# A change to a kernel

A Trainium2 kernel in raw Bass. Each change is traced through the code before it is run; then its result is given, and at the end why.

## The inputs

From the reference program:

~~~python
kernel_name = 'mk_vit_tower_cls_d2_tok_img256_r4_2bd8d9'
~~~

The reference program's inputs, by name, type and shape:

~~~text
x: float32 [4, 64, 64, 64]
cls_tok: float32 [1, 1, 64]
L0_tok_norm_w: float32 [64]
L0_tok_norm_b: float32 [64]
L0_tok_fc_w: float32 [1, 64]
L0_tok_fc_b: float32 [1]
L0_attn_Wqkv: float32 [64, 1536]
L0_attn_bqkv: float32 [1536]
L0_attn_W0: float32 [512, 64]
L0_attn_b0: float32 [64]
L0_ffn_ln1_w: float32 [64]
L0_ffn_ln2_w: float32 [64]
L0_ffn_wq: float32 [64, 64]
L0_ffn_wk: float32 [32, 64]
L0_ffn_wv: float32 [32, 64]
L0_ffn_wo: float32 [64, 64]
L0_ffn_router_w: float32 [8, 64]
L0_ffn_w1: float32 [8, 170, 64]
L0_ffn_w2: float32 [8, 64, 170]
L0_ffn_w3: float32 [8, 170, 64]
L1_attn_eig_vals: float32 [24]
L1_attn_eig_vecs: float32 [512, 24]
L1_attn_m_u: float32 [64, 64, 3]
L1_attn_m_phi: float32 [1536, 64]
L1_attn_m_y: float32 [64, 2, 64]
L1_ffn_w1s: float32 [255, 64]
L1_ffn_b1s: float32 [255]
L1_ffn_w2s: float32 [255, 64, 64]
L1_ffn_b2s: float32 [255, 64]
~~~

## The kernel

This version passes the check below. Parts that the changes do not touch are left out, as marked.

~~~python
from contextlib import ExitStack
import numpy as np
import concourse.bass as bass
from concourse import mybir
ALU = mybir.AluOpType
ACT = mybir.ActivationFunctionType
AX = mybir.AxisListType
F32 = mybir.dt.float32
I32 = mybir.dt.int32
U32 = mybir.dt.uint32
BF16 = mybir.dt.bfloat16
B, D, N = 4, 64, 2049
NTOK = 4096
# ... lines 14 to 21 left out
    before = (p[:, None] < p[None, :]) * 1.0
# ... lines 23 to 27 left out
    return np.concatenate(panels, axis=1).astype(np.float32)
EYE, MEAN64, ONES32, BEFORE, ONES, IOTA, CAUSAL, CAUSAL_T = range(8)
class Chain:
    def __init__(self, eng, sem):
        self.eng, self.sem, self.n = eng, sem, 0
# ... lines 33 to 36 left out
class Room:
# ... lines 38 to 43 left out
    def sb(self, name, shape, dt=F32):
        return self.ctx.enter_context(self.nc.sbuf_tensor(f"{self.stage}_{name}", shape, dt))
    def ps(self, name, shape, dt=F32):
        return self.ctx.enter_context(self.nc.psum_tensor(f"{self.stage}_{name}", shape, dt))
    def sem(self, name):
        self.sems.append(self.nc.alloc_semaphore(f"{self.stage}_{name}"))
        return self.sems[-1]
def stage_select(nc, x, cls_tok, norm_w, norm_b, fc_w, fc_b, consts, h_out, padded):
    NB = NTOK // 128
    with ExitStack() as ctx:
        r = Room(nc, ctx, "sel")
        X = r.sb("X", [128, 2, NTOK])
# ... lines 56 to 59 left out
        C = r.sb("C", [128, 8 * 128])
        vec = r.sb("vec", [128, 8])
        G = r.sb("G", [128, 2])
        S = r.sb("S", [128, 128])
        RS = r.sb("RS", [128, 128])
        P = r.sb("P", [128, 128])
        J = r.sb("J", [128, 128])
# ... lines 67 to 71 left out
        LP = r.sb("LP", [128, 128])
        CN = r.sb("CN", [128, 128])
        EX = r.sb("EX", [128, 128])
        ZR = r.sb("ZR", [128, 128])
        OFF = r.sb("OFF", [1, 128], I32)
        col = r.sb("col", [128, 12])
        T = r.sb("T", [128, 1], I32)
# ... lines 79 to 82 left out
        row = r.sb("row", [1, 4])
# ... lines 84 to 88 left out
        pT = r.ps("pT", [128, 2, 512])
# ... lines 90 to 93 left out
        loaded = r.sem("loaded")
# ... lines 95 to 103 left out
        dch = r.sem("dch")
# ... lines 105 to 116 left out
        stored = r.sem("stored")
# ... lines 118 to 125 left out
        xv = x.rearrange("b d h w -> b d (h w)")
        NCH = 2 * NTOK // 512
        flat = lambda t: t[:, :, :].rearrange("p g n -> p (g n)")
        NLOAD = 16 * (4 + 1 + 10)
        with nc.Block() as block:
# ... lines 131 to 237 left out
            def _(dve):
# ... lines 239 to 296 left out
                def before_blocks(counts):
                    ch(nc.vector.tensor_copy(CN[:, :], counts))
                    for b in range(4):
                        q = slice(32 * b, 32 * b + 32)
                        last = nc.vector.tensor_tensor_scan(J[:, q], CN[:, q], ZR[:, q], 0.0, ALU.add, ALU.add)
# ... lines 302 to 316 left out
                for b in range(4):
                    last = nc.vector.tensor_scalar(OFF[0:1, 32 * b:32 * b + 32], EX[0:1, 32 * b:32 * b + 32],
# ... lines 319 to 332 left out
def stage_norm(nc, name, h_in, outs, consts, kinds, weights):
    NC = WN // CH
    PARTS = 3
    PW = 4 * CH
    with ExitStack() as ctx:
        r = Room(nc, ctx, name)
        T = [r.sb(f"T{k}", [128, WN]) for k in range(1 + len(kinds))]
# ... lines 340 to 345 left out
        loaded = [r.sem(f"loaded{j}") for j in range(PARTS)]
        small_loaded = r.sem("small_loaded")
        padded = r.sem("padded")
        summed = r.sem("summed")
# ... lines 350 to 354 left out
        stored = r.sem("stored")
        NL = 1 + 2 * len(weights)
        steps = [(k, c) for k in range(len(kinds)) for c in range(NC)]
        order = []
# ... lines 359 to 367 left out
        cols = [(PW * j, min(PW * (j + 1), 2 * N)) for j in range(PARTS)]
# ... lines 369 to 457 left out
def stage_attn(nc, h_in, xn, wqkv, bqkv, w0, b0, consts, h_out):
    HEADS, HP = 8, 4
    M3 = N // 3
    TT, NT = 121, 17
# ... lines 462 to 464 left out
    PAD = 128
    NTURN = B * HP
    with ExitStack() as ctx:
# ... lines 468 to 478 left out
        xv = r.sb("xv", [65, 2, PAD + M3 + PAD])
# ... lines 480 to 487 left out
        acc = r.sb("acc", [128, NT, 64])
# ... lines 489 to 491 left out
        C = r.sb("C", [128, 8 * 128])
# ... lines 493 to 502 left out
        at = r.sb("at", [128, 2 * NT])
# ... lines 504 to 508 left out
        S = {n: r.sem(n) for n in names}
        xsv = xn.rearrange("d (s b m) -> d s b m", s=3, b=B)
        hv = h_in.rearrange("d (b n) -> d b n", b=B)
        ov = h_out.rearrange("d (b n) -> d b n", b=B)
        eye = C[:, 128 * EYE:128 * EYE + 128]
        G = [(g, min(8, NT - g)) for g in range(0, NT, 8)]
# ... lines 515 to 522 left out
        TURN_AT = {50 + 5 * j: j for j in range(len(G))}
# ... lines 524 to 536 left out
        with nc.Block() as block:
# ... lines 538 to 618 left out
            def _(pe):
# ... lines 620 to 677 left out
                def turn_columns(b, j):
                    t0, nt = G[j]
                    if j == 0:
                        pe.wait_ge(S["gathered"], b * (3 * HP) + 3 * HP)
                    else:
                        pe.wait_ge(S["y_ready"], len(G) * b + j)
                    for t in range(t0, t0 + nt):
                        o = 512 * ((t - t0) // 4) + TT * ((t - t0) % 4)
                        ins = nc.tensor.matmul(pP[0:64, o:o + TT], acc[0:TT, t, :], eye[0:TT, 0:TT], start=True, stop=True)
                    ins.then_inc(S["turned"], 1)
                for turn in range(NTURN):
                    b, hp, par = turn // HP, turn % HP, turn % 2
                    pe.wait_ge(S["swapped"], 64 * (turn + 1))
                    for n in range(PER):
# ... lines 692 to 695 left out
                        lo, hi = (k, k2) if h == 0 else (k2, k)
# ... lines 697 to 711 left out
            def _(act):
# ... lines 713 to 722 left out
                def piece_out(turn, i):
                    hp, par, c = turn % HP, turn % 2, i // 2
                    cols = slice(M3 * c, M3 * c + M3)
# ... lines 726 to 774 left out
            def _(dve):
# ... lines 776 to 806 left out
                def add_residual(b, j):
# ... lines 808 to 813 left out
                    for bank, (c, m, w, o) in bank_runs(t0, nt):
                        cols = slice(3 * m + c, 3 * (m + w - 1) + c + 1, 3)
# ... lines 816 to 851 left out
def stage_gqa(nc, xl, xr, wq, wk, wv, wo, rope, consts, x_out):
    T, NT, HD, H, KV = QT_T, QT_N, 16, 4, 2
    NPAD = T * NT
    GR = [(g, min(4, NT - g)) for g in range(0, NT, 4)]
    NG = len(GR)
    with ExitStack() as ctx:
        r = Room(nc, ctx, "gqa")
        C = r.sb("C", [128, 8 * 128])
# ... lines 860 to 863 left out
        wT = r.sb("wT", [64, 128])
# ... lines 865 to 876 left out
        zero = r.sb("zero", [T, 1 + NG])
# ... lines 878 to 891 left out
        pT = r.ps("pT", [128, 2, 512])
# ... lines 893 to 896 left out
        S = {n: r.sem(n) for n in names}
# ... lines 898 to 914 left out
        with nc.Block() as block:
            @block.sync
            def _(sp):
                sp.sem_inc(S["stored"], 16)
# ... lines 919 to 975 left out
            def _(pe):
# ... lines 977 to 982 left out
                with pe.Fori(0, B) as b:
# ... lines 984 to 1035 left out
                    def values(n):
                        h, g, s, t0, k = P2[n]
                        acc = (h * NG + g) % 2
# ... lines 1039 to 1096 left out
            def _(act):
# ... lines 1098 to 1105 left out
                with act.Fori(0, B) as b:
# ... lines 1107 to 1126 left out
                    for n, (h, g, s, t0, k) in enumerate(P2):
                        act.wait_ge(S["scored_t"], len(P2) * b + n + 1)
                        if n >= 4:
                            act.wait_ge(S["summed"], len(P2) * b + n - 3)
                        nc.scalar.activation(PT[:, n % 4, 0:T * k], pS[0:T, n % 4, 0:T * k], ACT.Exp).then_inc(S["exped"], 1)
                    for g, (g0, k) in enumerate(GR):
# ... lines 1133 to 1135 left out
                        nc.scalar.copy(YF[:, g % 2, 0:T * k], pT[:, g % 2, 0:T * k]).then_inc(S["y_back_out"], 1)
            @block.vector
            def _(dve):
                dve.sem_inc(S["x_ready"], 1)
                dve.wait_ge(S["loaded"], 16 * 6)
                dve.wait_ge(S["init"], NI)
                DCH = 4 * NG + 5 * H + NG
                with dve.Fori(0, B) as b:
                    c = 0
                    def ch(ins):
                        nonlocal c
                        c += 1
                        ins.then_inc(S["dch"], 1)
                        dve.wait_ge(S["dch"], DCH * b + c)
                    for g, (g0, k) in enumerate(GR):
# ... lines 1151 to 1169 left out
                        nc.vector.tensor_tensor(pb[:, 2], R1[:, 0:k, :], pb[:, 1], ALU.subtract).then_inc(S["parted"], 1)
# ... lines 1171 to 1175 left out
                    def split_maxima(h):
# ... lines 1177 to 1182 left out
                        ch(nc.vector.tensor_tensor(nm[:, h, :], nr[:, h, :], tm[:, :, 1], ALU.subtract))
# ... lines 1184 to 1190 left out
                    def sums(h, g):
                        g0, k = GR[g]
                        dve.wait_ge(S["summed"], len(P2) * b + last_of[h, g] + 1)
# ... lines 1194 to 1212 left out
                    dve.wait_ge(S["stored"], 16 * b + 16)
                    def divide(g):
# ... lines 1215 to 1220 left out
                        for t in range(k):
                            ins = nc.vector.tensor_tensor(YK[:, g % 2, t, 0:64].rearrange("p (h d) -> p h d", h=H), pv[:, t, :, 0:16],
                                                          rec[:, g % 2, t, :].rearrange("p (h a) -> p h a", a=1).to_broadcast((T, H, 16)), ALU.mult)
                        ins.then_inc(S["y_scaled"], 1)
                    def add_input(g):
                        g0, k = GR[g]
                        dve.wait_ge(S["y_mixed"], NG * b + g + 1)
                        w = min(T * (g0 + k), N) - T * g0
                        nc.vector.tensor_tensor(XO[:, T * g0:T * g0 + w], pA[0:64, g % 2, 0:w], xlb[:, T * g0:T * g0 + w], ALU.add).then_inc(S["x_ready"], 1)
                    divide(0)
                    for g in range(1, NG):
                        divide(g)
                        add_input(g - 1)
                    add_input(NG - 1)
                    DC = c
                assert DC == 4 * NG + 5 * H + NG, DC
MT, MK = 121, 4
# ... lines 1238 to 1405 stand in the diff
                    c += 1
                    ins.then_inc(S["dch"], 1)
# ... lines 1408 to 1472 stand in the diff
    KG = 4
    NGR = K // KG
    BL = 128
    NI = (N + BL - 1) // BL
    SPAN = BL + TAPS
    VW = 768
    L, NCH = 17, 121
    LEVELS = 7
    NY = L * NCH
    WIN = [(o, min(512, N - o)) for o in range(0, N, 512)]
    UW = 2 + NI * BL
    with ExitStack() as ctx:
# ... lines 1485 to 1503 left out
        at = 5 * NP * KG * 128
# ... lines 1505 to 1508 left out
        pZ = r.ps("pZ", [128, 2, 512])
        pW = r.ps("pW", [128, 4, 512])
        pR = r.ps("pR", [128, 512])
        pQ = r.ps("pQ", [128, 512])
        names = ("loaded small_loaded init v_turned v_out v_stored nat_ready nat_turned nat_out root lam_ready mb_ready filters0 filters1 "
                 "z_ready z_out direct conv_ready added local_ready local_added response_ready response_out "
                 "ends_out powers_out powers_turned powers_natural powers_squared carried ends_added "
                 "full_ready full_added resid resid_added stored").split()
        S = {n: r.sem(n) for n in names}
        NW = NP * len(WIN)
        NLOAD, NSMALL = 4, 7
        uv, hv, ov = u, h_in, h_out
# ... lines 1521 to 1524 left out
        def backwards(ap):
            *outer, (one, cols) = [list(x) for x in ap.ap]
# ... lines 1527 to 1532 left out
        with nc.Block() as block:
            @block.sync
            def _(sp):
                sp.dma_start(eye[:, :], consts[:, 0:128]).then_inc(S["small_loaded"], 16)
                sp.dma_start(ev[:, :, :], eig_vecs.rearrange("(a p) k -> p a k", p=128)).then_inc(S["small_loaded"], 16)
                sp.dma_start(lam[:, 0, :], eig_vals.rearrange("(a k) -> a k", a=1).to_broadcast((128, K))).then_inc(S["small_loaded"], 16)
# ... lines 1539 to 1542 left out
                sp.wait_ge(S["init"], NINIT)
# ... lines 1544 to 1550 left out
                for g in range(NGR):
                    if g >= 2:
                        sp.wait_ge(S["conv_ready"], NW * (g - 1) + 1)
                    sp.dma_start(Hk[:, g % 2, :, :], bass.AP(vt, g * KG * VW, [[1, 128], [VW, KG], [1, SPAN]])).then_inc(S[f"filters{g % 2}"], 16)
                sp.wait_ge(S["conv_ready"], NW * NGR + 1)
                for half in range(2):
                    q = slice(64 * half, 64 * half + 64)
                    sp.dma_start(room[q, 0:NP * N], hv[:, 2 * half * N:(2 * half + 2) * N]).then_inc(S["resid"], 16)
                sp.wait_ge(S["full_added"], L)
                for half in range(2):
                    q = slice(64 * half, 64 * half + 64)
                    sp.dma_start(ov[:, 2 * half * N:(2 * half + 2) * N].rearrange("d (p n) -> d p n", p=NP), Y[q, :, 0:N]).then_inc(S["stored"], 16)
                sp.wait_ge(S["stored"], 32)
            @block.gpsimd
            def _(pool):
                n = 0
                def first(ins):
                    nonlocal n
                    n += 1
                    ins.then_inc(S["init"], 1)
                    pool.wait_ge(S["init"], n)
# ... lines 1572 to 1579 left out
                pool.wait_ge(S["resid"], 32)
# ... lines 1581 to 1584 left out
            def _(pe):
                pe.sem_inc(S["conv_ready"], 1)
# ... lines 1587 to 1598 left out
                pe.wait_ge(S["loaded"], 16 * NLOAD)
                pe.wait_ge(S["nat_out"], 5)
                for n in range(NW):
                    p, (o, w) = n // len(WIN), WIN[n % len(WIN)]
                    if n >= 4:
                        pe.wait_ge(S["added"], n - 3)
# ... lines 1605 to 1716 left out
                    nc.vector.tensor_copy(ACC[:, p, o:o + w], pW[:, n % 4, 0:w]).then_inc(S["added"], 1)
# ... lines 1718 to 1724 left out
                            nc.vector.tensor_tensor(ACC[:, p, o:o + w], ACC[:, p, o:o + w], pW[:, (NW + NW * q + n) % 4, 0:w], ALU.add).then_inc(S["added"], 1)
# ... lines 1726 to 1762 left out
def stage_tree(nc, xn, h_in, w1s, b1s, w2s, b2s, pidx, consts, sorted_x, by_token, out):
    NT = MK * NCHUNK
    PBASE = [sum(2 ** (2 * j + 1) for j in range(k)) for k in range(PAIRS)]
    with ExitStack() as ctx:
        r = Room(nc, ctx, "tree")
        C = r.sb("C", [128, 8 * 128])
        W1 = r.sb("W1", [128, 256])
        W2 = r.sb("W2", [128, 170, 2, 64])
# ... lines 1771 to 1804 left out
        hs = r.sb("hs", [64, 2, MC])
# ... lines 1806 to 1818 left out
        S = {n: r.sem(n) for n in names}
        last = lambda a: a.rearrange("p (k a) -> p k a", a=1)
        NINIT = 8
        BACK = [(0, 4), (4, 8), (8, 12), (12, NCHUNK)]
        with nc.Block() as block:
            @block.sync
            def _(sp):
# ... lines 1826 to 1835 left out
                w2v, b2v = w2s.rearrange("n d o -> d n o"), b2s.rearrange("(a n) o -> a n o", a=1)
                for k in range(PAIRS):
                    up, kids = 2 ** (2 * k), 2 ** (2 * k + 1)
# ... lines 1839 to 1903 left out
                nc.tensor.transpose(pX[0:64, 0, 128:255], win[0:127, 1, :], C[0:127, 0:127]).then_inc(S["w_turned"], 1)
# ... lines 1905 to 1956 left out
            def _(act):
# ... lines 1958 to 1965 left out
                with act.Fori(0, NCHUNK) as i:
# ... lines 1967 to 1972 left out
                    nc.scalar.copy(XP[:, :, :], pX[0:MT, 0, :].rearrange("p (t d) -> p t d", t=MK)[:, :, 0:64]).then_inc(S["xp_ready"], 1)
                    act.wait_ge(S["xp_ready"], i + 1)
                    nc.scalar.copy(PAY[:, bass.ds(i * MK, MK), 0:64], XP[:, :, :]).then_inc(S["x_out"], 1)
                    act.wait_ge(S["g_raw"], i + 1)
                    nc.scalar.activation(G8b[:, :, :], G8[:, :, :], ACT.Gelu).then_inc(S["g_ready"], 1)
                with act.Fori(0, SLOT_TILES // (2 * TG)) as i:
                    for j in range(2 * TG):
                        act.wait_ge(S["t_turned"], 2 * TG * i + j + 1)
                        act.wait_ge(S["t_ready"], 2 * TG * i + j - 1 + 2)
                        nc.scalar.copy(xT[0:64, j % 2, :], pX[0:64, j % 2, 0:128]).then_inc(S["t_out"], 1)
                for c in range(NCHUNK):
                    act.wait_ge(S["o_ready"], c + 1)
                    full = min(MK, (B * N - MC * c) // MT)
                    act.dma_start(out[MC * c:MC * c + MT * full, :].rearrange("(t p) d -> p t d", p=MT),
                                  GA[:, MK * c:MK * c + full, :]).then_inc(S["o0"], 16)
                    if full < MK:
                        rest = B * N - MC * c - MT * full
                        act.dma_start(out[MC * c + MT * full:B * N, :], GA[0:rest, MK * c + full, :]).then_inc(S["o0"], 16)
                act.wait_ge(S["o0"], 16 * (NCHUNK + 1))
            @block.vector
            def _(dve):
                dve.sem_inc(S["scaled"], 2)
                dve.sem_inc(S["y_ready"], TG + 1)
                dve.sem_inc(S["yt_free"], 2)
                dve.wait_ge(S["loaded"], 16 * 5)
                dve.wait_ge(S["init"], NINIT)
                cc = 0
                def ch0(ins):
                    nonlocal cc
                    cc += 1
                    ins.then_inc(S["dch"], 1)
                    dve.wait_ge(S["dch"], cc)
# ... lines 2005 to 2010 left out
                nc.vector.tensor_scalar(Z0[:, :, PAYLOAD - 1], px[:, 0:1].to_broadcast((128, 12)), float(NTOT), None, ALU.add).then_inc(S["id_filled"], 1)
# ... lines 2012 to 2015 left out
                    def ch(ins):
                        nonlocal c
                        c += 1
                        ins.then_inc(S["lvl"], 1)
                        dve.wait_ge(S["lvl"], PER * i + c)
# ... lines 2021 to 2052 left out
                dve.wait_ge(S["chunk_done"], NCHUNK)
                dve.wait_ge(S["x_out"], NCHUNK)
# ... lines 2055 to 2058 left out
                ch0(nc.vector.tensor_tensor(base[:, :], CE[:, :], tf[:, :], ALU.subtract))
# ... lines 2060 to 2069 left out
                for k in range(NCHUNK):
                    q = slice(MK * k, MK * k + MK)
                    ch0(nc.vector.tensor_tensor(OB[:, :, :], O[:, q, :],
                                                base[0:MT, :].rearrange("p (a l) -> p a l", a=1).to_broadcast((MT, MK, LEAVES)), ALU.mult))
                    ch0(nc.vector.tensor_reduce(BS[:, q], OB[:, :, :], AX.X, ALU.add))
                nc.vector.tensor_tensor(SLOT[:, :], BS[:, :], RK[:, :], ALU.add).then_inc(S["slots_ready"], 1)
                with dve.Fori(0, SLOT_TILES // (2 * TG)) as i:
                    for j in range(2 * TG):
                        q = j // TG
                        dve.wait_ge(S["t_ready"], 2 * TG * i + j + 1 + 2)
                        nc.vector.tensor_tensor(pr[:, j % 2, :, :], pY[:, j % 2, :].rearrange("p (l o) -> p l o", l=LEVELS),
                                                last(xt[:, q, j % TG, WEIGHTS]).to_broadcast((128, LEVELS, 64)), ALU.mult).then_inc(S["scaled"], 1)
                        if j % TG == 0:
                            dve.wait_ge(S["yt_free"], 2 * i + q + 1)
                            number = xt[:, q, :, PAYLOAD - 1]
                            nc.vector.scalar_tensor_tensor(out=spare[:, :], in0=number, scalar=float(NTOT), in1=TB[:, bass.ds((2 * i + q) * TG, TG)],
# ... lines 2086 to 2089 left out
                        nc.vector.tensor_reduce(yt[:, q, j % TG, :], pr[:, j % 2, :, :].rearrange("p l o -> p o l"), AX.X, ALU.add).then_inc(S["y_ready"], 1)
                for c in range(NCHUNK):
                    for k, (c0, c1) in enumerate(BACK):
                        if c == c0:
                            dve.wait_ge(S[f"back{k}"], 16)
                    dve.wait_ge(S["h_turned"], c + 1)
                    g = GA[:, MK * c:MK * c + MK, :]
                    nc.vector.tensor_tensor(g, g, pX[0:MT, c % 2, 0:64 * MK].rearrange("p (t d) -> p t d", t=MK), ALU.add).then_inc(S["o_ready"], 1)
def vit_tower(nc, a, out):
    def scratch(name, shape):
        return nc.dram_tensor(name, shape, F32).ap()
    h0, h1, h2, h3 = (scratch(f"h{k}", (D, NTOT)) for k in range(4))
    x_att, x_ln, x_rms, x_mid, x_moe, x_stu, x_tree = (
        scratch(n, (D, NTOT)) for n in "x_att x_ln x_rms x_mid x_moe x_stu x_tree".split())
# ... lines 2104 to 2109 stand in the diff
                 c, real(h0), [h1, x_mid])
    stage_norm(nc, "n0", real(h0), [real(x_att)], c, ["ln"], [])
    stage_attn(nc, real(h0), real(x_att), a["L0_attn_Wqkv"], a["L0_attn_bqkv"], a["L0_attn_W0"], a["L0_attn_b0"], c, real(h1))
# ... lines 2113 to 2119 stand in the diff
    stage_norm(nc, "n5", real(h3), [x_tree], c, ["ln"], [])
    stage_tree(nc, x_tree, real(h3), a["L1_ffn_w1s"], a["L1_ffn_b1s"], a["L1_ffn_w2s"], a["L1_ffn_b2s"], a["tile_numbers"], c,
               sorted_x, by_token, out)
def kernel(**inputs):
    import concourse.bacc as bacc
# ... lines 2125 to 2135 stand in the diff
           for name, a in arrays.items()}
    out = nc.dram_tensor("out", (B * N, D), F32, kind="ExternalOutput").ap()
    vit_tower(nc, aps, out)
    result = run_bass_kernel_spmd(nc, [arrays], core_ids=[0])
    return result.results[0]["out"].reshape(B, N, D)
~~~

## The check

Each version is built for the chip and then run in the instruction-level simulator with its race detector on. The run must end, and the outputs must be finite and agree with the reference within bounds. A version can fail by a data race, a semaphore race, a deadlock, NaN or inf, wrong values, a read of memory that it has not written, or a refusal by the build. The simulator fills memory that was never written with NaN and refuses most reads of bytes that still belong to an earlier tile. The race detector takes semaphore waits and drains, with what follows from them, as order. Queue order serves between TensorE's matmuls and transposes, except in the row-tile case below; on another engine it does not order a compute instruction's write after an earlier compute instruction's read, whatever the distance. It also counts as data races, when nothing orders them, two engines on one PSUM bank and 32-partition quadrant, reads included; two matmuls from different row tiles of one tiling mode into one bank and quadrant; and two Pool instructions in which different Q7 cores both read or both write the same 16 partitions, the cores being counted from each operand's start partition. A wait on an engine's compute instruction covers its earlier compute instructions. Most reads of SBUF or PSUM bytes last written under another tensor's name are refused, padding included.

## Change 1, to the kernel above

~~~diff
--- before.py
+++ after.py
@@ -1238,168 +1238,202 @@
 MC = MT * MK
 NCHUNK = 17
 NTOT = MC * NCHUNK
-def stage_moe(nc, h_in, xp, f, router_w, w1, w2, w3, lower, consts, h_out):
-    E, HID, HH = 8, 170, 85
-    NH = 2 * E
+def stage_moe(nc, h_in, xp, f, router_w, w1, w2, w3, wd, consts, h_out):
+    E, NPAIR, NG = 8, 4, 12
     NT = MK * NCHUNK
-    LP = 4
+    HT = NT // 2
+    SD = MC // 2
+    TAIL = 170 - 128
     with ExitStack() as ctx:
         r = Room(nc, ctx, "moe")
         C = r.sb("C", [128, 8 * 128])
-        low = r.sb("low", [128, 64])
-        W1 = r.sb("W1", [128, NH, HH])
-        W3 = r.sb("W3", [128, NH, HH])
-        W2 = r.sb("W2", [HH, NH, 64])
-        in1 = r.sb("in1", [HH, NH, 64])
-        in3 = r.sb("in3", [HH, NH, 64])
-        in2 = r.sb("in2", [64, E, HID])
-        rin = r.sb("rin", [E, 64])
+        in13 = r.sb("in13", [128, NPAIR, 3, 128])
+        in2 = r.sb("in2", [128, 2, 3, 128])
+        rin = r.sb("rin", [E, 2, 64])
+        W13 = r.sb("W13", [128, NG, 128])
+        W2 = r.sb("W2", [128, 6, 128])
         RW = r.sb("RW", [128, E])
+        rev = r.sb("rev", [128, E])
         fs = r.sb("fs", [128, NTOT])
-        hx = r.sb("hx", [64, 2, MC])
-        hs = r.sb("hs", [64, MC])
         P = r.sb("P", [MT, NT, E])
         Q = r.sb("Q", [MT, NT, E])
+        F1 = r.sb("F1", [MT, NT, E])
+        F2 = r.sb("F2", [MT, NT, E])
         mx = r.sb("mx", [MT, NT])
-        GTt = r.sb("GTt", [MT, NT, E, E])
-        EQt = r.sb("EQt", [MT, NT, E, E])
-        rank = r.sb("rank", [MT, NT, E])
         wt = r.sb("wt", [MT, NT, E])
-        sg = r.sb("sg", [HH, 2, MC])
-        hh = r.sb("hh", [HH, 4, MC])
-        tmp = r.sb("tmp", [MT, 2, MK, 64])
-        acc = r.sb("acc", [MT, MK, 128])
-        zero = r.sb("zero", [MT, MK, 64])
-        out = r.sb("out", [64, MC])
-        p1 = r.ps("p1", [128, 2, 512])
-        p3 = r.ps("p3", [128, 2, 512])
+        wT = r.sb("wT", [128, 5, MT])
+        xw = r.sb("xw", [128, 3, MK, E, MT])
+        sg = r.sb("sg", [128, 3, MC])
+        hh = r.sb("hh", [128, 4, MC])
+        hx = r.sb("hx", [128, 2, 2, SD])
+        hs = r.sb("hs", [128, 2, SD])
+        out = r.sb("out", [128, 2, SD])
+        p1 = r.ps("p1", [128, 3, 512])
+        p3 = r.ps("p3", [128, 3, 512])
         po = r.ps("po", [128, 2, 512])
-        pR = r.ps("pR", [128, 512])
-        pT = r.ps("pT", [128, 512])
-        names = ("loaded fs_loaded init w_turned w_out resid routed dch lch exp_in exp_out up_ready silu_done "
-                 "hid_ready down_ready weighed added acc_turned out_ready stored").split()
+        names = ("loaded w_loaded fa_loaded fb_loaded zeroed w_turned w_out routed dch exp_in exp_out wt_ready wt_turned wt_out "
+                 "wd_stored xw_ready up1 up3 silu_done hid_ready down_done summed out_ready").split()
         S = {n: r.sem(n) for n in names}
-        NLOAD = 6 * 16
-        TURN_AT = 6
-        logits = lambda half: (pR, pT)[half][0:MT, 0:E * NT // 2].rearrange("p (t e) -> p t e", e=E)
-        turns = [("r", 0)] + [(k, j) for k in ("w1", "w3", "w2") for j in range(NH)]
+        wb_loaded = [r.sem(f"wb_loaded{k}") for k in range(3)]
+        hx_loaded = [r.sem(f"hx_loaded{k}") for k in range(2)]
+        stored = [r.sem(f"stored{k}") for k in range(2)]
+        logits = lambda half: po[0:MT, half, 0:E * HT].rearrange("p (t e) -> p t e", e=E)
+        hv = h_in.rearrange("d (c s t) -> c s d t", s=2, t=SD)
+        xv = xp.rearrange("d (c s t) -> c s d t", s=2, t=SD)
+        ov = h_out.rearrange("d (c s t) -> c s d t", s=2, t=SD)
+        lo, hi = slice(0, 64), slice(64, 128)
+        half_cols = (slice(0, MT * HT), slice(MT * HT, NTOT))
+        def gates_done(n):
+            return n + n // 3 + (1 if n % 3 == 2 else 0)
         with nc.Block() as block:
             @block.sync
             def _(sp):
-                sp.sem_inc(S["stored"], 16)
                 sp.dma_start(C[:, :], consts).then_inc(S["loaded"], 16)
-                sp.dma_start(low[:, :], lower).then_inc(S["loaded"], 16)
-                sp.dma_start(in1[:, :, :], w1.rearrange("e (i p) d -> p (e i) d", i=2)).then_inc(S["loaded"], 16)
-                sp.dma_start(in3[:, :, :], w3.rearrange("e (i p) d -> p (e i) d", i=2)).then_inc(S["loaded"], 16)
-                sp.dma_start(in2[:, :, :], w2.rearrange("e d p -> d e p")).then_inc(S["loaded"], 16)
-                sp.dma_start(rin[:, :], router_w).then_inc(S["loaded"], 16)
-                for k in range(LP):
-                    q = slice(NTOT // LP * k, NTOT // LP * (k + 1))
-                    sp.dma_start(fs[0:64, q], f[:, q]).then_inc(S["fs_loaded"], 16)
-                with sp.Fori(0, NCHUNK) as i:
+                for a in range(2):
+                    sp.dma_start(rin[:, a, :], router_w).then_inc(S["loaded"], 16)
+                sp.dma_start(fs[lo, half_cols[0]], f[:, half_cols[0]]).then_inc(S["fa_loaded"], 16)
+                sp.dma_start(fs[hi, half_cols[1]], f[:, half_cols[1]]).then_inc(S["fa_loaded"], 16)
+                sp.wait_ge(S["zeroed"], 2)
+                for k, w in enumerate((w1, w3)):
+                    wv = w.rearrange("(p two) h d -> two h p d", two=2)
+                    cols = slice(64 * k, 64 * k + 64)
+                    sp.dma_start(in13[:, :, 0, cols], wv[0][0:128]).then_inc(S["w_loaded"], 16)
+                    sp.dma_start(in13[:, :, 2, cols], wv[1][0:128]).then_inc(S["w_loaded"], 16)
+                    sp.dma_start(in13[0:TAIL, :, 1, cols], wv[0][128:170]).then_inc(S["w_loaded"], 16)
+                    sp.dma_start(in13[64:64 + TAIL, :, 1, cols], wv[1][128:170]).then_inc(S["w_loaded"], 16)
+                w2v = w2.rearrange("(q p two) d h -> q two d p h", p=2, two=2)
+                for q, rows in enumerate((lo, hi)):
+                    sp.dma_start(in2[rows, :, 0, :], w2v[q, 0][:, :, 0:128]).then_inc(S["w_loaded"], 16)
+                    sp.dma_start(in2[rows, :, 2, :], w2v[q, 1][:, :, 0:128]).then_inc(S["w_loaded"], 16)
+                    sp.dma_start(in2[rows, :, 1, 0:TAIL], w2v[q, 0][:, :, 128:170]).then_inc(S["w_loaded"], 16)
+                    sp.dma_start(in2[rows, :, 1, 64:64 + TAIL], w2v[q, 1][:, :, 128:170]).then_inc(S["w_loaded"], 16)
+                sp.dma_start(fs[hi, half_cols[0]], f[:, half_cols[0]]).then_inc(S["fb_loaded"], 16)
+                sp.dma_start(fs[lo, half_cols[1]], f[:, half_cols[1]]).then_inc(S["fb_loaded"], 16)
+                def residual(i):
+                    if i >= 2:
+                        sp.wait_ge(S["summed"], i - 1)
+                    for s, rows in enumerate((lo, hi)):
+                        sp.dma_start(hx[rows, i % 2, 0, :], hv[i, s]).then_inc(hx_loaded[i % 2], 16)
+                        sp.dma_start(hx[rows, i % 2, 1, :], xv[i, s]).then_inc(hx_loaded[i % 2], 16)
+                def spread(i):
+                    if i >= 3:
+                        sp.wait_ge(S["up3"], gates_done(NG * (i - 2)))
+                    row = wd[MK * E * i:MK * E * (i + 1), :].rearrange("(a k e) j -> a k e j", a=1, e=E)
+                    sp.dma_start(xw[hi, i % 3, :, :, :], row.to_broadcast((64, MK, E, MT))).then_inc(wb_loaded[i % 3], 16)
+                for i in range(2):
+                    residual(i)
+                sp.wait_ge(S["wt_out"], 2)
+                sp.dma_start(wd[0:512, :].rearrange("(b r) j -> r b j", b=4), wT[:, 0:4, :]).then_inc(S["wd_stored"], 16)
+                sp.dma_start(wd[512:544, :], wT[0:32, 4, :]).then_inc(S["wd_stored"], 16)
+                sp.wait_ge(S["wd_stored"], 32)
+                for i in range(3):
+                    spread(i)
+                for i in range(NCHUNK):
                     sp.wait_ge(S["out_ready"], i + 1)
-                    sp.dma_start(hx[:, 0, :], h_in[:, bass.ds(i * MC, MC)]).then_inc(S["resid"], 16)
-                    sp.dma_start(hx[:, 1, :], xp[:, bass.ds(i * MC, MC)]).then_inc(S["resid"], 16)
-                    sp.wait_ge(S["out_ready"], i + 1 + 1)
-                    sp.dma_start(h_out[:, bass.ds(i * MC, MC)], out[:, :]).then_inc(S["stored"], 16)
-                sp.wait_ge(S["stored"], 16 * NCHUNK + 16)
+                    for s, rows in enumerate((lo, hi)):
+                        sp.dma_start(ov[i, s], out[rows, i % 2, :]).then_inc(stored[i % 2], 16)
+                    if i + 3 < NCHUNK:
+                        spread(i + 3)
+                    if i + 2 < NCHUNK:
+                        residual(i + 2)
+                sp.wait_ge(stored[0], 32 * ((NCHUNK + 1) // 2))
+                sp.wait_ge(stored[1], 32 * (NCHUNK // 2))
             @block.gpsimd
             def _(pool):
-                for n, m in enumerate((W1[:, :, :], W3[:, :, :], RW[:, :], fs[64:128, :], acc[:, :, :], zero[:, :, :])):
-                    nc.gpsimd.memset(m, 0.0).then_inc(S["init"], 1)
-                    pool.wait_ge(S["init"], n + 1)
-                with pool.Fori(0, NCHUNK) as i:
-                    for e in range(E):
-                        if e == 0:
-                            pool.wait_ge(S["acc_turned"], i + 1)
-                        pool.wait_ge(S["weighed"], E * i + e + 1)
-                        a = acc[:, :, 0:64]
-                        t = tmp[:, e % 2, :, :]
-                        if e > 0:
-                            pool.wait_ge(S["added"], E * i + e)
-                            nc.gpsimd.tensor_tensor(a, a, t, ALU.add).then_inc(S["added"], 1)
-                        else:
-                            nc.gpsimd.tensor_tensor(a, t, zero[:, :, :], ALU.add).then_inc(S["added"], 1)
+                nc.gpsimd.memset(in13[:, :, 1, :], 0.0).then_inc(S["zeroed"], 1)
+                nc.gpsimd.memset(in2[:, :, 1, :], 0.0).then_inc(S["zeroed"], 1)
+                pool.wait_ge(S["fa_loaded"], 32)
+                pool.wait_ge(S["fb_loaded"], 32)
+                for i in range(NCHUNK):
+                    pool.wait_ge(wb_loaded[i % 3], 16 * (i // 3 + 1))
+                    if i > 0:
+                        pool.wait_ge(S["summed"], i)
+                    x = fs[hi, MC * i:MC * i + MC].rearrange("p (k a j) -> p k a j", k=MK, a=1).to_broadcast((64, MK, E, MT))
+                    nc.gpsimd.tensor_tensor(xw[hi, i % 3, :, :, :], xw[hi, i % 3, :, :, :], x, ALU.mult).then_inc(S["xw_ready"], 1)
+                    pool.wait_ge(hx_loaded[i % 2], 64 * (i // 2 + 1))
+                    pool.wait_ge(S["xw_ready"], i + 1)
+                    if i >= 2:
+                        pool.wait_ge(S["out_ready"], i - 1)
+                    nc.gpsimd.tensor_tensor(hs[:, i % 2, :], hx[:, i % 2, 0, :], hx[:, i % 2, 1, :], ALU.add).then_inc(S["summed"], 1)
             @block.tensor
             def _(pe):
-                pe.sem_inc(S["acc_turned"], 1)
-                pe.wait_ge(S["loaded"], NLOAD)
-                pe.wait_ge(S["init"], 6)
-                for n, (k, j) in enumerate(turns):
+                pe.wait_ge(S["loaded"], 48)
+                nc.tensor.transpose(p3[:, 2, 0:E], rin[:, :, :].rearrange("e a d -> e (a d)"), C[0:E, 0:E]).then_inc(S["w_turned"], 1)
+                pe.wait_ge(S["w_out"], 1)
+                pe.wait_ge(S["fa_loaded"], 32)
+                for t in range(HT):
+                    for half, rows in enumerate((lo, hi)):
+                        T = HT * half + t
+                        nc.tensor.matmul(logits(half)[:, t, :], fs[rows, MT * T:MT * T + MT], RW[rows, :],
+                                         start=True, stop=True).then_inc(S["routed"], 1)
+                pe.wait_ge(S["w_loaded"], 16 * 16)
+                for g in range(NG):
+                    ins = nc.tensor.transpose(p1[:, g // 4, 128 * (g % 4):128 * (g % 4) + 128], in13[:, g // 3, g % 3, :], C[:, 0:128])
+                    if g % 4 == 3:
+                        ins.then_inc(S["w_turned"], 1)
+                for g in range(6):
+                    ins = nc.tensor.transpose(p3[:, g // 4, 128 * (g % 4):128 * (g % 4) + 128], in2[:, g // 3, g % 3, :], C[:, 0:128])
+                    if g in (3, 5):
+                        ins.then_inc(S["w_turned"], 1)
+                pe.wait_ge(S["wt_ready"], 1)
+                for k in range(5):
+                    m = min(128, E * NT - 128 * k)
+                    ins = nc.tensor.transpose(po[0:m, k // 4, MT * (k % 4):MT * (k % 4) + MT],
+                                              wt[:, 16 * k:16 * k + m // E, :].rearrange("p t e -> p (t e)"), C[0:MT, 0:MT])
+                    if k >= 3:
+                        ins.then_inc(S["wt_turned"], 1)
+                pe.wait_ge(S["w_out"], 6)
+                pe.wait_ge(S["fb_loaded"], 32)
+                def up(i, g):
+                    n = NG * i + g
+                    if n >= 3:
+                        pe.wait_ge(S["hid_ready"], n - 2)
+                    nc.tensor.matmul(p1[:, n % 3, 0:MC], W13[lo, g, :], fs[lo, MC * i:MC * i + MC], start=True, stop=True).then_inc(S["up1"], 1)
+                    if g == 0:
+                        pe.wait_ge(S["xw_ready"], i + 1)
+                    p, t = g // 3, g % 3
+                    for cols, e in (((slice(0, 128), 2 * p),), ((lo, 2 * p), (hi, 2 * p + 1)), ((slice(0, 128), 2 * p + 1),))[t]:
+                        nc.tensor.matmul(p3[cols, n % 3, 0:MC], W13[hi, g, cols], xw[hi, i % 3, :, e, :], start=True, stop=True).then_inc(S["up3"], 1)
+                def down(i, g):
+                    n = NG * i + g
+                    pe.wait_ge(S["hid_ready"], n + 1)
+                    if g == 0 and i < 2:
+                        pe.wait_ge(S["wt_out"], 2)
+                    if g == 0 and i >= 2:
+                        pe.wait_ge(S["out_ready"], i - 1)
+                    p, t = g // 3, g % 3
+                    for s, rows in enumerate((lo, hi)):
+                        nc.tensor.matmul(po[rows, i % 2, 0:SD], W2[:, 3 * (p % 2) + t, 64 * (p // 2):64 * (p // 2) + 64],
+                                         hh[:, n % 4, SD * s:SD * s + SD], start=(g == 0), stop=(g == NG - 1)).then_inc(S["down_done"], 1)
+                for n in range(NG * NCHUNK):
+                    up(n // NG, n % NG)
                     if n >= 2:
-                        pe.wait_ge(S["w_out"], n - 1)
-                    if k == "r":
-                        ins = nc.tensor.transpose(p1[0:64, n % 2, 0:E], rin[:, :], C[0:E, 0:E])
-                    elif k == "w2":
-                        ins = nc.tensor.transpose(p1[0:HH, n % 2, 0:64], in2[:, j // 2, HH * (j % 2):HH * (j % 2) + HH], C[0:64, 0:64])
-                    else:
-                        ins = nc.tensor.transpose(p1[0:64, n % 2, 0:HH], (in1 if k == "w1" else in3)[:, j, :], C[0:HH, 0:HH])
-                    ins.then_inc(S["w_turned"], 1)
-                pe.wait_ge(S["w_out"], len(turns))
-                pe.wait_ge(S["fs_loaded"], 16 * LP)
-                for t in range(NT):
-                    ins = nc.tensor.matmul(logits(t // (NT // 2))[:, t % (NT // 2), :], fs[:, MT * t:MT * t + MT], RW[:, :], start=True, stop=True)
-                ins.then_inc(S["routed"], 1)
-                def down(i, e, first=False):
-                    if not first or e >= 2:
-                        pe.wait_ge(S["weighed"], E * i + (e - 1))
-                    for t in range(MK):
-                        for q in range(2):
-                            ins = nc.tensor.matmul(po[0:MT, e % 2, 64 * t:64 * t + 64], hh[:, (2 * e + q) % 4, MT * t:MT * t + MT],
-                                                   W2[:, 2 * e + q, :], start=(q == 0), stop=(q == 1))
-                    ins.then_inc(S["down_ready"], 1)
-                def turn_columns(i):
-                    pe.wait_ge(S["added"], E * i + E)
-                    for t in range(MK):
-                        ins = nc.tensor.transpose(pT[:, MT * t:MT * t + MT], acc[:, t, :], C[0:MT, 0:MT])
-                    ins.then_inc(S["acc_turned"], 1)
-                def chunk(i, first):
-                    x = fs[:, 0:MC] if first else fs[:, bass.ds(i * MC, MC)]
-                    for j in range(NH):
-                        if not first or j >= 2:
-                            pe.wait_ge(S["hid_ready"], NH * i + (j - 1))
-                        nc.tensor.matmul(p1[0:HH, j % 2, 0:MC], W1[:, j, :], x, start=True, stop=True)
-                        nc.tensor.matmul(p3[0:HH, j % 2, 0:MC], W3[:, j, :], x, start=True, stop=True).then_inc(S["up_ready"], 1)
-                        if j % 2 and j >= 3:
-                            down(i, (j - 3) // 2, first)
-                        if j == 1 and not first:
-                            down(i - 1, E - 1)
-                        if j == TURN_AT and not first:
-                            turn_columns(i - 1)
-                chunk(0, True)
-                with pe.Fori(1, NCHUNK) as i:
-                    chunk(i, False)
-                pe.wait_ge(S["hid_ready"], NH * NCHUNK)
-                down(NCHUNK - 1, E - 1)
-                turn_columns(NCHUNK - 1)
+                        down((n - 2) // NG, (n - 2) % NG)
+                for n in range(NG * NCHUNK - 2, NG * NCHUNK):
+                    down(n // NG, n % NG)
             @block.scalar
             def _(act):
-                act.wait_ge(S["init"], 6)
-                for n, (k, j) in enumerate(turns):
-                    act.wait_ge(S["w_turned"], n + 1)
-                    if k == "r":
-                        ins = nc.scalar.copy(RW[0:64, :], p1[0:64, n % 2, 0:E])
-                    elif k == "w2":
-                        ins = nc.scalar.copy(W2[:, j, :], p1[0:HH, n % 2, 0:64])
-                    else:
-                        ins = nc.scalar.copy((W1 if k == "w1" else W3)[0:64, j, :], p1[0:64, n % 2, 0:HH])
-                    ins.then_inc(S["w_out"], 1)
+                act.wait_ge(S["w_turned"], 1)
+                nc.scalar.copy(RW[:, :], p3[:, 2, 0:E]).then_inc(S["w_out"], 1)
                 act.wait_ge(S["exp_in"], 1)
                 nc.scalar.activation(P[:, :, :], Q[:, :, :], ACT.Exp).then_inc(S["exp_out"], 1)
-                def chunk(i, first):
-                    for j in range(NH):
-                        act.wait_ge(S["up_ready"], NH * i + (j + 1))
-                        if not first or j >= 2:
-                            act.wait_ge(S["hid_ready"], NH * i + (j - 1))
-                        nc.scalar.activation(sg[:, j % 2, :], p1[0:HH, j % 2, 0:MC], ACT.Silu).then_inc(S["silu_done"], 1)
-                chunk(0, True)
-                with act.Fori(1, NCHUNK) as i:
-                    chunk(i, False)
+                for k in range(3):
+                    act.wait_ge(S["w_turned"], 2 + k)
+                    nc.scalar.copy(W13[:, 4 * k:4 * k + 4, :], p1[:, k, :].rearrange("p (g h) -> p g h", h=128)).then_inc(S["w_out"], 1)
+                for k, m in enumerate((4, 2)):
+                    act.wait_ge(S["w_turned"], 5 + k)
+                    nc.scalar.copy(W2[:, 4 * k:4 * k + m, :], p3[:, k, 0:128 * m].rearrange("p (g h) -> p g h", h=128)).then_inc(S["w_out"], 1)
+                act.wait_ge(S["wt_turned"], 1)
+                nc.scalar.copy(wT[:, 0:4, :], po[:, 0, 0:4 * MT].rearrange("p (k j) -> p k j", j=MT)).then_inc(S["wt_out"], 1)
+                act.wait_ge(S["wt_turned"], 2)
+                nc.scalar.copy(wT[0:32, 4, :], po[0:32, 1, 0:MT]).then_inc(S["wt_out"], 1)
+                for n in range(NG * NCHUNK):
+                    act.wait_ge(S["up1"], n + 1)
+                    if n >= 3:
+                        act.wait_ge(S["hid_ready"], n - 2)
+                    nc.scalar.activation(sg[:, n % 3, :], p1[:, n % 3, 0:MC], ACT.Silu).then_inc(S["silu_done"], 1)
             @block.vector
             def _(dve):
-                dve.sem_inc(S["out_ready"], 1)
-                dve.wait_ge(S["loaded"], NLOAD)
-                dve.wait_ge(S["init"], 6)
                 c = 0
                 def ch(ins):
                     nonlocal c
@@ -1408,65 +1442,51 @@
                     dve.wait_ge(S["dch"], c)
                 last = lambda a: a.rearrange("p (k a) -> p k a", a=1)
                 over = lambda a: last(a).to_broadcast((MT, NT, E))
-                dve.wait_ge(S["routed"], 1)
+                order = rev[0:MT, :].rearrange("p (a e) -> p a e", a=1).to_broadcast((MT, NT, E))
+                dve.wait_ge(S["loaded"], 48)
+                ch(nc.vector.tensor_scalar(rev[:, :], C[:, 128 * IOTA:128 * IOTA + E], -1.0, 8.0, ALU.mult, ALU.add))
+                dve.wait_ge(S["routed"], NT)
                 for half in range(2):
-                    ins = nc.vector.tensor_reduce(mx[:, NT // 2 * half:NT // 2 * (half + 1)], logits(half), AX.X, ALU.max)
+                    ins = nc.vector.tensor_reduce(mx[:, HT * half:HT * (half + 1)], logits(half), AX.X, ALU.max)
                 ch(ins)
                 for half in range(2):
-                    q = slice(NT // 2 * half, NT // 2 * (half + 1))
-                    ins = nc.vector.tensor_tensor(Q[:, q, :], logits(half), last(mx[:, q]).to_broadcast((MT, NT // 2, E)), ALU.subtract)
+                    q = slice(HT * half, HT * (half + 1))
+                    ins = nc.vector.tensor_tensor(Q[:, q, :], logits(half), last(mx[:, q]).to_broadcast((MT, HT, E)), ALU.subtract)
                 ins.then_inc(S["exp_in"], 1)
                 dve.wait_ge(S["exp_out"], 1)
                 ch(nc.vector.tensor_reduce(mx[:, :], P[:, :, :], AX.X, ALU.add))
                 ch(nc.vector.reciprocal(mx[:, :], mx[:, :]))
                 ch(nc.vector.tensor_tensor(P[:, :, :], P[:, :, :], over(mx[:, :]), ALU.mult))
-                pe_ = P[:, :, :].rearrange("p t (e a) -> p t e a", a=1).to_broadcast((MT, NT, E, E))
-                pj = P[:, :, :].rearrange("p (t a) j -> p t a j", a=1).to_broadcast((MT, NT, E, E))
-                nc.vector.tensor_tensor(GTt[:, :, :, :], pj, pe_, ALU.is_gt)
-                ch(nc.vector.tensor_tensor(EQt[:, :, :, :], pj, pe_, ALU.is_equal))
-                lo = low[0:MT, :].rearrange("p (a k) -> p a k", a=1).to_broadcast((MT, NT, E * E))
-                eq = EQt[:, :, :, :].rearrange("p t e j -> p t (e j)")
-                ch(nc.vector.tensor_tensor(eq, eq, lo, ALU.mult))
-                ch(nc.vector.tensor_tensor(GTt[:, :, :, :], GTt[:, :, :, :], EQt[:, :, :, :], ALU.add))
-                ch(nc.vector.tensor_reduce(rank[:, :, :].rearrange("p t e -> p (t e)"), GTt[:, :, :, :].rearrange("p t e j -> p (t e) j"),
-                                           AX.X, ALU.add))
-                ch(nc.vector.scalar_tensor_tensor(out=rank[:, :, :], in0=rank[:, :, :], scalar=1.5, in1=P[:, :, :],
-                                                  op0=ALU.is_lt, op1=ALU.mult))
-                ch(nc.vector.tensor_reduce(mx[:, :], rank[:, :, :], AX.X, ALU.add))
+                def first_of_largest(flag, scores):
+                    ch(nc.vector.tensor_reduce(mx[:, :], scores[:, :, :], AX.X, ALU.max))
+                    ch(nc.vector.tensor_tensor(flag[:, :, :], scores[:, :, :], over(mx[:, :]), ALU.is_equal))
+                    ch(nc.vector.tensor_tensor(flag[:, :, :], flag[:, :, :], order, ALU.mult))
+                    ch(nc.vector.tensor_reduce(mx[:, :], flag[:, :, :], AX.X, ALU.max))
+                    ch(nc.vector.tensor_tensor(flag[:, :, :], flag[:, :, :], over(mx[:, :]), ALU.is_equal))
+                first_of_largest(F1, P)
+                ch(nc.vector.scalar_tensor_tensor(out=Q[:, :, :], in0=F1[:, :, :], scalar=-4.0, in1=P[:, :, :], op0=ALU.mult, op1=ALU.add))
+                first_of_largest(F2, Q)
+                ch(nc.vector.tensor_tensor(F1[:, :, :], F1[:, :, :], F2[:, :, :], ALU.add))
+                ch(nc.vector.tensor_tensor(P[:, :, :], P[:, :, :], F1[:, :, :], ALU.mult))
+                ch(nc.vector.tensor_reduce(mx[:, :], P[:, :, :], AX.X, ALU.add))
                 ch(nc.vector.tensor_scalar(mx[:, :], mx[:, :], 1e-9, None, ALU.add))
                 ch(nc.vector.reciprocal(mx[:, :], mx[:, :]))
-                ch(nc.vector.tensor_tensor(wt[:, :, :], rank[:, :, :], over(mx[:, :]), ALU.mult))
-                def weigh(i, e, first=False):
-                    dve.wait_ge(S["down_ready"], E * i + (e + 1))
-                    if not first or e >= 2:
-                        dve.wait_ge(S["added"], E * i + (e - 1))
-                    w = wt[:, 0:MK, e] if first else wt[:, bass.ds(i * MK, MK), e]
-                    nc.vector.tensor_tensor(tmp[:, e % 2, :, :], po[0:MT, e % 2, 0:64 * MK].rearrange("p (t d) -> p t d", d=64),
-                                            last(w).to_broadcast((MT, MK, 64)), ALU.mult).then_inc(S["weighed"], 1)
+                nc.vector.tensor_tensor(wt[:, :, :], P[:, :, :], over(mx[:, :]), ALU.mult).then_inc(S["wt_ready"], 1)
                 def result(i):
-                    dve.wait_ge(S["resid"], 32 * i + 32)
-                    dve.wait_ge(S["stored"], 16 * i + 16)
-                    nc.vector.tensor_tensor(hs[:, :], hx[:, 0, :], hx[:, 1, :], ALU.add).then_inc(S["lch"], 1)
-                    dve.wait_ge(S["lch"], i + 1)
-                    dve.wait_ge(S["acc_turned"], i + 1 + 1)
-                    nc.vector.tensor_tensor(out[:, :], pT[0:64, 0:MC], hs[:, :], ALU.add).then_inc(S["out_ready"], 1)
-                def chunk(i, first):
-                    for j in range(NH):
-                        dve.wait_ge(S["silu_done"], NH * i + (j + 1))
-                        if j % 2 == 0 and (not first or j >= 4):
-                            dve.wait_ge(S["down_ready"], E * i + ((j - 4) // 2 + 1))
-                        nc.vector.tensor_tensor(hh[:, j % 4, :], sg[:, j % 2, :], p3[0:HH, j % 2, 0:MC], ALU.mult).then_inc(S["hid_ready"], 1)
-                        if j % 2 and j >= 5:
-                            weigh(i, (j - 5) // 2, first)
-                        if j in (1, 3) and not first:
-                            weigh(i - 1, E - 2 + j // 2)
-                        if j == TURN_AT + 1 and not first:
-                            result(i - 1)
-                chunk(0, True)
-                with dve.Fori(1, NCHUNK) as i:
-                    chunk(i, False)
-                weigh(NCHUNK - 1, E - 2)
-                weigh(NCHUNK - 1, E - 1)
+                    dve.wait_ge(S["down_done"], 2 * NG * (i + 1))
+                    dve.wait_ge(S["summed"], i + 1)
+                    if i >= 2:
+                        dve.wait_ge(stored[i % 2], 32 * (i // 2))
+                    nc.vector.tensor_tensor(out[:, i % 2, :], po[:, i % 2, 0:SD], hs[:, i % 2, :], ALU.add).then_inc(S["out_ready"], 1)
+                for n in range(NG * NCHUNK):
+                    i, g = n // NG, n % NG
+                    dve.wait_ge(S["silu_done"], n + 1)
+                    dve.wait_ge(S["up3"], gates_done(n + 1))
+                    if n >= 4:
+                        dve.wait_ge(S["down_done"], 2 * (n - 3))
+                    nc.vector.tensor_tensor(hh[:, n % 4, :], sg[:, n % 3, :], p3[:, n % 3, 0:MC], ALU.mult).then_inc(S["hid_ready"], 1)
+                    if g == 3 and i > 0:
+                        result(i - 1)
                 result(NCHUNK - 1)
 def stage_stu(nc, u, h_in, eig_vals, eig_vecs, m_u, m_phi, m_y, consts, vpad, h_out):
     K, TAPS, NP = 24, 512, 2
@@ -2104,6 +2124,7 @@
     filters = scratch("filters", (24, 768))
     sorted_x = scratch("sorted_x", (SLOT_TILES * ST, PAYLOAD))
     by_token = scratch("by_token", (YROWS, 64))
+    route_weights = scratch("route_weights", (8 * MK * NCHUNK, MT))
     real = lambda t: t[:, 0:B * N]
     c = a["consts"]
     stage_select(nc, a["x"], a["cls_tok"], a["L0_tok_norm_w"], a["L0_tok_norm_b"], a["L0_tok_fc_w"], a["L0_tok_fc_b"],
@@ -2113,7 +2134,7 @@
     stage_norm(nc, "n1", real(h1), [real(x_ln), real(x_rms)], c, ["ln", "rms"], [a["L0_ffn_ln1_w"]])
     stage_gqa(nc, real(x_ln), real(x_rms), a["L0_ffn_wq"], a["L0_ffn_wk"], a["L0_ffn_wv"], a["L0_ffn_wo"], a["rope"], c, real(x_mid))
     stage_norm(nc, "n3", real(x_mid), [x_moe], c, ["rms"], [a["L0_ffn_ln2_w"]])
-    stage_moe(nc, h1, x_mid, x_moe, a["L0_ffn_router_w"], a["L0_ffn_w1"], a["L0_ffn_w2"], a["L0_ffn_w3"], a["lower"], c, h2)
+    stage_moe(nc, h1, x_mid, x_moe, a["L0_ffn_router_w"], a["L0_ffn_w1"], a["L0_ffn_w2"], a["L0_ffn_w3"], route_weights, c, h2)
     stage_norm(nc, "n4", real(h2), [real(x_stu)], c, ["ln"], [])
     stage_stu(nc, real(x_stu), real(h2), a["L1_attn_eig_vals"], a["L1_attn_eig_vecs"], a["L1_attn_m_u"], a["L1_attn_m_phi"],
               a["L1_attn_m_y"], c, filters, real(h3))
@@ -2125,11 +2146,9 @@
     from concourse.bass_utils import run_bass_kernel_spmd
     nc = bacc.Bacc("TRN2", target_bir_lowering=False, num_devices=1)
     p = np.arange(128)
-    e = np.arange(8)
     arrays = {name: np.ascontiguousarray(a) for name, a in inputs.items()}
     arrays["consts"] = shape_constants()
     arrays["rope"] = rope_tables()
-    arrays["lower"] = np.tile((e[None, :] < e[:, None]).reshape(1, 64), (128, 1)).astype(np.float32)
     arrays["tile_numbers"] = (p[:, None] + 128 * np.arange(2)[None, :]).astype(np.float32)
     arrays = {f"in_{name}": a for name, a in arrays.items()}
     aps = {name[3:]: nc.dram_tensor(name, a.shape, mybir.dt.from_np(a.dtype), kind="ExternalInput").ap()
~~~

### Trace

1. The diff, hunk by hunk.
- Buffers: `in13`, `in2`, `rin`, `W13`, `W2`, `rev`, `F1`, `F2`, `wT`, `xw`, `sg`, `hh`, `hx`, `hs`, `out` are new or reshaped. PSUM becomes `p1` (3 banks), `p3` (3), `po` (2).
- sync: weight loads, split `fs` loads, a DRAM round trip through `wd`, chunk loads and stores on slot semaphores.
- gpsimd: two memsets, then per chunk an `xw` multiply and an `hs` sum.
- tensor: router transpose, logits, 12+6 weight transposes, 5 `wt` transposes, `up`/`down` pipeline.
- scalar: copies, one Exp, 204 Silu.
- vector: new top-two selection, `hh` products, `result`.
- Tail: `route_weights` scratch added, `lower` removed.

2. Space and semaphores. PSUM is 3+3+2 = 8 banks, exactly full. In SBUF the largest are `xw` 3·4·8·121·4 = 46464 bytes and `fs` 32912; with the rest the sum is about 137 KB, well below the limit. The names and lists give about 30 semaphores, small against the 256 on the core, of which some are reserved.

3. Weight layout. `wv[0][0:128]` is [128,4,64], matching `in13[:, :, 0, cols]`. Tails of 42 go to rows 0:42 and 64:106 of slot 1; `memset(in13[:, :, 1, :])` zeroes the remainder, and `sp.wait_ge(S["zeroed"], 2)` orders it before the loads. DMAs number 8+8 = 16, matching `16 * 16`. After transposition, partitions 0:64 of `W13` hold w1 and 64:128 hold w3. `W2` index 3·(p%2)+t with columns 64·(p//2) matches the `(q p two)` split. Nothing unwritten is transposed.

4. Weight evacuation. `w_turned` goes 1, 2, 3, 4 (p1 banks), 5, 6 (p3 banks 0 and 1); scalar waits 1, then 2+k, then 5+k. `w_out` ends at 1+3+2 = 6, which PE awaits before `up(0,0)`. That covers the reads of every p1 and p3 bank.

5. Do row tiles collide in the logits? Lower rows write `po` bank 0 and upper rows bank 1, so the two row tiles never share a bank. Each matmul increments `routed`: 68, matching NT. Half 0 reads `fs[lo]` columns 0:4114 and half 1 `fs[hi]` columns 4114:8228, both under `fa_loaded` 32. `RW` is filled on all 128 partitions because `rin` holds the router twice. Every matmul has start=True, which clears bits but not neighbouring data, as the Trainium skill's PSUM page has it.

6. Selection. `rev` = 8 − iota, so the earliest expert gets the largest mark if the IOTA panel counts 0.. along columns; the panel's construction is left out. The flag times `order`, max, then equality leaves one expert. Q = P − 4·F1 removes it, and the second pass finds the next. Each dependent step is closed by `ch`; the two subtracts end in `exp_in`, and `exp_out` is awaited before `mx` is rewritten. Equal scores are broken in index order, as the removed rank did.

7. Route weights. Transposes k=0..3 fill `po` bank 0 to column 484; k=4 has m=32 and writes bank 1. Scalar reads bank 0 after `wt_turned` 1 while PE may write bank 1: different banks. The earlier vector reads of `po` precede `wt_ready`. `wd` row 8T+e is stored by two DMAs, and `wd_stored` 32 precedes `spread`. Rows 32i..32i+32 become [4,8,121], which agrees with T=4i+k.

8. `xw` slots. `spread(3)` waits `up3` ≥ gates_done(12) = 16, the four matmuls of each of four pairs in chunk 0. At i=16 it waits gates_done(168) = 224, so chunks 0..13 are finished. The function itself gives 1, 3, 4, 5, 7, 8, matching 1+2+1 per triple. `wb_loaded` reaches 16 per reuse, with one DMA in flight per semaphore.

9. Could Q7 cores conflict? The multiply starts at partition 64 (cores 0–3 there), while the sum starts at 0 (cores 4–7 on the same partitions). The GPSIMD page warns that consecutive Pool instructions are no barrier. `pool.wait_ge(S["xw_ready"], i + 1)` stands before the sum and `pool.wait_ge(S["summed"], i)` before the next multiply. For i=0, the memsets precede it: `fb_loaded` comes from DMAs issued after sync waited `zeroed` 2, so order follows.

10. `up`. n=0..2 take three fresh banks; n=3 waits `hid_ready` 1, so Silu 0 and product 0 have read p1 and p3 bank 0. p1 receives only row tile 0 and p3 only row tile 64 in the loop. Both halves at t=1 come from the same row tile and write partitions 0:64 and 64:128. Is the moving operand `xw[hi, i%3, :, e, :]`, [64,4,121] against a 484-column output, acceptable? The count agrees and it needs two free dims; whether the builder wants equal ranks is not shown.

11. `hh` and `down`. Product n=4 waits `down_done` 2, the two reads of unit 0; n=203 waits 400, units 0..199. PE runs up(n), then down(n−2), which needs `hid_ready` n−1; the product for n−2 needs only down(n−6). No cycle. The two accumulation groups occupy quadrants 0–1 and 2–3 of one bank; start at g=0 clears only its own, so the sums survive.

12. `result`. At chunk i, g=3, it waits `down_done` 24i, and down(12i−1) follows up(12i+1), already fed by earlier products. Chunk 2's `down` waits `out_ready` 1, result(0), issued at n=15. The last waits 408 = 24·17. `po` is the only PSUM input.

13. `hx`, `hs`, `out`. Four DMAs give 64 per chunk on `hx_loaded[i%2]`, and `residual(2)` waits `summed` 1. `hs` slot reuse waits `out_ready` i−1. `out` at i=2 waits `stored[0]` 32; the finals are 288 and 256 for 9 and 8 chunks. Half s at columns 242s agrees with `hh[:, .., SD*s..]` and the `(c s t)` views.

14. Startup and mid-run deadlock. Sync gives residuals 0 and 1, then waits `wt_out` 2, which depends on loads already issued and, through `wt_ready`, on the logits, Exp and selection; none of these waits for a later sync instruction. Pool at i=2 has finished its multiply before waiting `out_ready` 1, and result(0) needs just `xw_ready` 2. Spread(3) is issued after out 0, while chunks 1 and 2 are already supplied. No cycle.

15. Removals. The old zeroing of `fs[64:128]` is unneeded: both halves are fully loaded, and `pool` and PE wait `fb_loaded`. `lower` and `e` have no printed use left. The widths still reach 8228 in `h_in`, `xp`, `f` and `h_out`.

16. Weighing. No fault was found. The riskiest access is the Pool multiply beside the full-width sum, closed by the `xw_ready` and `summed` waits. The residual risk is builder acceptance of the strided matmul operand and the unseen IOTA panel. The forecast is a pass.

Verdict before the run: it passes the check (chance of passing: 83 in 100).

### Result

The version passed the check. It also gave the right result on a Trainium2 chip.

## Why change 1 passed

A near version failed with a data race:

~~~text
RaceCondition: Serialization hazard (Pool instruction with Q7 core 0 reading SBUF partitions 64-79 then Pool instruction with Q7 core 4 reading SBUF partitions 64-79): the earlier instruction is Pool instruction #364 and engine Pool is only synchronized with Pool instructions through #363 when the current instruction issues; two Q7 cores both reading, or both writing, the same 16 SBUF partitions at the same time can corrupt data and hang the Pool engine (seen on trn2 hardware). Make the Pool engine wait for the earlier instruction's completion before it issues the current one.
Earlier instruction:
[cut]
~~~

From that version to this one:

~~~diff
--- before.py
+++ after.py
@@ -1347,7 +1347,10 @@
                 for i in range(NCHUNK):
                     pool.wait_ge(wb_loaded[i % 3], 16 * (i // 3 + 1))
+                    if i > 0:
+                        pool.wait_ge(S["summed"], i)
                     x = fs[hi, MC * i:MC * i + MC].rearrange("p (k a j) -> p k a j", k=MK, a=1).to_broadcast((64, MK, E, MT))
                     nc.gpsimd.tensor_tensor(xw[hi, i % 3, :, :, :], xw[hi, i % 3, :, :, :], x, ALU.mult).then_inc(S["xw_ready"], 1)
                     pool.wait_ge(hx_loaded[i % 2], 64 * (i // 2 + 1))
+                    pool.wait_ge(S["xw_ready"], i + 1)
                     if i >= 2:
                         pool.wait_ge(S["out_ready"], i - 1)
~~~

The riskiest place is the Pool queue. The multiply on `xw[hi, i % 3, :, :, :]` starts at partition 64, so core 0 serves partitions 64-79. The sum on `hx[:, i % 2, 0, :]` starts at 0, so core 4 serves those same partitions. The deciding rule, from the message, is that two Q7 cores must not both read or both write the same 16 partitions at once; the GPSIMD page adds that consecutive Pool instructions are no barrier between cores.

Two lines close it. `pool.wait_ge(S["xw_ready"], i + 1)` stands between the multiply and the sum of one chunk. `pool.wait_ge(S["summed"], i)` stands between that sum and the next multiply. Both were absent from the near version. Its message has core 0 reading 64-79 first, then core 4, with Pool synchronised only through #363 and not #364. That is the order multiply then sum, likely the pair that the `xw_ready` wait separates. The reverse order, which the `summed` wait prevents, was not reported by that run. The wait on `hx_loaded` between the two instructions covers DMA arrivals, not the multiply.

The memsets are ordered before the first multiply through `zeroed` and then `fb_loaded`.

The trace in hindsight. The forecast was right. Step 9 decided it: it counted the cores from each operand's start partition, found cores 0–3 against 4–7 on partitions 64 to 127, and closed both directions with the two waits that the near version lacks. Recounted and holding: 137348 bytes of SBUF, 30 semaphores, `gates_done(12)` = 16 and `gates_done(168)` = 224, 400 for product 203, 408 at the end, 288 and 256 for the stores. The pass settles two open doubts for this build: step 10's shape of the `xw` moving operand is accepted, and step 6's guess about the left-out IOTA panel gives right selections for the tested inputs. The chip run also gave the right result.

To carry over. When a change puts Pool instructions whose operands start at different partitions next to each other, count the Q7 cores from each start and require a wait from which the earlier instruction's completion follows, or an explicit drain, wherever different cores both read or both write the same 16 partitions, including around the loop into the next trip.
